# A change to a kernel

A Trainium2 kernel in Tile for eight cores. Each change is traced through the code before it is run; then its result is given, and at the end why.

## The reference

~~~python
import numpy as np
import jax
import jax.numpy as jnp
def _softmax(x, axis=-1):
    return jax.nn.softmax(x, axis=axis)
def _gelu(x):
    return jax.nn.gelu(x, approximate=True)
def _silu(x):
    return jax.nn.silu(x)
def _sigmoid(x):
    return jax.nn.sigmoid(x)
def _layernorm(x, axis=-1, eps=1e-05):
    m = jnp.mean(x, axis=axis, keepdims=True)
    v = jnp.var(x, axis=axis, keepdims=True)
    return (x - m) / jnp.sqrt(v + eps)
def _scatter_add(tgt, idx, src, axis=0):
    return tgt.at[idx].add(src)
def _segment_sum(src, seg, n):
    return jax.ops.segment_sum(src, seg, n)
kernel_name = 'mk_flamingo_gated_d1_seqx_r4_29505f'
def setup_float32(seed: int=0):
    np.random.seed(seed)
    _w = jnp.asarray
    def _rec_inputs():
        import jax
        import jax.numpy as jnp
        _rk = jax.random.key(0)
        x = 7.22e-05 + 1 * jax.random.normal(jax.random.fold_in(_rk, 1), (8, 256, 512), jnp.float32)
        _lenS = 256 - jax.random.randint(jax.random.fold_in(_rk, 7), (8,), 0, max(1, 256 // 4) + 1, jnp.int32)
        _lenS2 = 256 - jax.random.randint(jax.random.fold_in(_rk, 8), (8,), 0, max(1, 256 // 4) + 1, jnp.int32)
        _ctx_2048P = jax.random.normal(jax.random.fold_in(_rk, 11), (8, 16, 512), jnp.float32)
        _ctx_2048c = jax.random.dirichlet(jax.random.fold_in(_rk, 511), 0.3 * jnp.ones((16,), jnp.float32), (8, 256))
        _ctx_2048t = jnp.einsum('bsk,bkd->bsd', _ctx_2048c, _ctx_2048P)
        _ctx_2048t = _ctx_2048t * jax.lax.rsqrt(jnp.mean(jnp.square(_ctx_2048t)) + 1e-12) * 0.953939
        ctx_2048 = 4.13588e-05 + 0.999923 * (_ctx_2048t + 0.3 * jax.random.normal(jax.random.fold_in(_rk, 611), (8, 256, 512), jnp.float32))
        _g = jax.random.normal(jax.random.fold_in(_rk, 9001), (2, 1), jnp.float32)
        _g = jnp.sign(_g) * jnp.maximum(jnp.abs(_g), 1.0) + (_g == 0) * 1.0
        g_xattn = _g[0]
        g_ffn = _g[1]
        return (x, ctx_2048, g_xattn, g_ffn)
    x, ctx_2048, g_xattn, g_ffn = _rec_inputs()
    def _L0_xattn_setup():
        import jax, jax.numpy as jnp
        import numpy as np
        N_HEADS = 16
        K_CH = 256 // N_HEADS
        SCALE = 1.0 / np.sqrt(K_CH)
        key = jax.random.key(0)
        ks = jax.random.split(key, 10)
        B, C, T = (4, 256, 512)
        Cout = 256
        xavier = lambda k, o, i: jax.random.uniform(k, (o, i), jnp.float32, -1.0, 1.0) * np.sqrt(6.0 / (o + i))
        return {'x': jax.random.normal(ks[0], (B, C, T), jnp.float32), 'c': jax.random.normal(ks[1], (B, C, T), jnp.float32), 'Wq': xavier(ks[2], C, C), 'bq': jnp.zeros((C,), jnp.float32), 'Wk': xavier(ks[3], C, C), 'bk': jnp.zeros((C,), jnp.float32), 'Wv': xavier(ks[4], C, C), 'bv': jnp.zeros((C,), jnp.float32), 'Wo': xavier(ks[5], Cout, C), 'bo': jnp.zeros((Cout,), jnp.float32)}
    _L0_xattn_all = _L0_xattn_setup()
    _L0_xattn_in = {k: v for k, v in _L0_xattn_all.items() if k in ('Wq', 'bq', 'Wk', 'bk', 'Wv', 'bv', 'Wo', 'bo')}
    del _L0_xattn_all
    def _L0_ffn_setup():
        import jax, jax.numpy as jnp
        import numpy as np
        NUM_EXPERTS = 12
        TOP_K = 2
        FFN_DIM = 320
        HIDDEN = 512
        key = jax.random.key(0)
        k0, k1, k2, k3, k4 = jax.random.split(key, 5)
        B, S, H, F, E = (4, 256, HIDDEN, FFN_DIM, NUM_EXPERTS)
        hidden_states = jax.random.normal(k0, (B, S, H), dtype=jnp.float32)
        gate_w = jax.random.normal(k1, (E, H), dtype=jnp.float32) * 0.02
        w1 = jax.random.normal(k2, (E, F, H), dtype=jnp.float32) * 0.02
        w2 = jax.random.normal(k3, (E, H, F), dtype=jnp.float32) * 0.02
        w3 = jax.random.normal(k4, (E, F, H), dtype=jnp.float32) * 0.02
        return {'hidden_states': hidden_states, 'gate_w': gate_w, 'w1': w1, 'w2': w2, 'w3': w3}
    _L0_ffn_all = _L0_ffn_setup()
    _L0_ffn_in = {k: v for k, v in _L0_ffn_all.items() if k in ('gate_w', 'w1', 'w2', 'w3')}
    del _L0_ffn_all
    return {'x': x, 'ctx_2048': ctx_2048, 'g_xattn': g_xattn, 'g_ffn': g_ffn, 'L0_xattn_Wq': _L0_xattn_in['Wq'], 'L0_xattn_bq': _L0_xattn_in['bq'], 'L0_xattn_Wk': _L0_xattn_in['Wk'], 'L0_xattn_bk': _L0_xattn_in['bk'], 'L0_xattn_Wv': _L0_xattn_in['Wv'], 'L0_xattn_bv': _L0_xattn_in['bv'], 'L0_xattn_Wo': _L0_xattn_in['Wo'], 'L0_xattn_bo': _L0_xattn_in['bo'], 'L0_ffn_gate_w': _L0_ffn_in['gate_w'], 'L0_ffn_w1': _L0_ffn_in['w1'], 'L0_ffn_w2': _L0_ffn_in['w2'], 'L0_ffn_w3': _L0_ffn_in['w3']}
def reference_float32(x, ctx_2048, g_xattn, g_ffn, L0_xattn_Wq, L0_xattn_bq, L0_xattn_Wk, L0_xattn_bk, L0_xattn_Wv, L0_xattn_bv, L0_xattn_Wo, L0_xattn_bo, L0_ffn_gate_w, L0_ffn_w1, L0_ffn_w2, L0_ffn_w3):
    import jax
    import jax.numpy as jnp
    def _L0_xattn_ref(x, c, Wq, bq, Wk, bk, Wv, bv, Wo, bo):
        import jax, jax.numpy as jnp
        import numpy as np
        N_HEADS = 16
        K_CH = 256 // N_HEADS
        SCALE = 1.0 / np.sqrt(K_CH)
        B, C, T = x.shape
        H, K = (N_HEADS, K_CH)
        q = jnp.einsum('oc,bct->bot', Wq, x) + bq[None, :, None]
        k = jnp.einsum('oc,bct->bot', Wk, c) + bk[None, :, None]
        v = jnp.einsum('oc,bct->bot', Wv, c) + bv[None, :, None]
        q = q.reshape(B, H, K, T)
        k = k.reshape(B, H, K, -1)
        v = v.reshape(B, H, K, -1)
        scores = jnp.einsum('bhkt,bhks->bhts', q, k) * SCALE
        p = jax.nn.softmax(scores, axis=-1)
        out = jnp.einsum('bhts,bhks->bhkt', p, v)
        out = out.reshape(B, H * K, T)
        return jnp.einsum('oc,bct->bot', Wo, out) + bo[None, :, None]
    def _L0_ffn_ref(hidden_states, gate_w, w1, w2, w3):
        import jax, jax.numpy as jnp
        import numpy as np
        NUM_EXPERTS = 12
        TOP_K = 2
        FFN_DIM = 320
        HIDDEN = 512
        B, S, H = hidden_states.shape
        x = hidden_states.reshape(-1, H)
        T = x.shape[0]
        logits = x @ gate_w.T
        probs = jax.nn.softmax(logits, axis=-1)
        top_w, top_i = jax.lax.top_k(probs, TOP_K)
        top_w = top_w / jnp.sum(top_w, axis=-1, keepdims=True)
        cw = jnp.zeros((T, NUM_EXPERTS), dtype=x.dtype)
        cw = cw.at[jnp.arange(T)[:, None], top_i].add(top_w)
        out = jnp.zeros_like(x)
        for e in range(NUM_EXPERTS):
            h = jax.nn.silu(x @ w1[e].T) * (x @ w3[e].T)
            out = out + h @ w2[e].T * cw[:, e:e + 1]
        return out.reshape(B, S, H)
    x = x + jnp.tanh(g_xattn[0]) * _L0_xattn_ref(_layernorm(x, axis=-1), ctx_2048, L0_xattn_Wq, L0_xattn_bq, L0_xattn_Wk, L0_xattn_bk, L0_xattn_Wv, L0_xattn_bv, L0_xattn_Wo, L0_xattn_bo)
    x = x + jnp.tanh(g_ffn[0]) * _L0_ffn_ref(_layernorm(x, axis=-1), L0_ffn_gate_w, L0_ffn_w1, L0_ffn_w2, L0_ffn_w3)
    return x
_drawn_inputs = setup_float32
def setup_float32(seed=0):
    import zlib
    import numpy as np
    out = dict(_drawn_inputs(seed))
    spreads = {'L0_xattn_bq': (0.0, 0.294),
     'L0_xattn_bk': (0.0, 0.8),
     'L0_xattn_bv': (0.0, 0.1),
     'L0_xattn_bo': (0.0, 0.1)}
    factors = {}
    for name, (base, spread) in spreads.items():
        noise = np.random.default_rng([zlib.crc32(name.encode()), seed]).standard_normal(out[name].shape)
        drawn = base * np.exp(spread * noise) if base else spread * noise
        out[name] = jnp.asarray(drawn.astype(out[name].dtype))
    for name, factor in factors.items():
        out[name] = (out[name] * factor).astype(out[name].dtype)
    return out
def setup_inputs():
    return {k: jnp.asarray(v).astype(jnp.bfloat16) for k, v in setup_float32(0).items()}
def reference(**inputs):
    out = reference_float32(**{k: v.astype(jnp.float32) for k, v in inputs.items()})
    return jax.tree.map(lambda v: v.astype(jnp.bfloat16), out)
~~~

## The kernel

This version passes the check below. Parts that the changes do not touch are left out, as marked.

~~~python
from concourse import mybir, bass
from concourse.masks import make_identity, make_upper_triangular
from concourse.libnrt import PhysicalAddress, logical_to_physical_core_id, get_dma_mask_from_physical
bf16 = mybir.dt.bfloat16
f32 = mybir.dt.float32
AF = mybir.ActivationFunctionType
ALU = mybir.AluOpType
PAIR = ("core_a", "core_b")
ALL = ("core_a", "core_b", "hbm")
CAP = 64
SCORE_LIMIT = 72.0
def input_shard_spec():
    return {
        "x": (ALL, None, None),
        "ctx_2048": (ALL, None, None),
        "L0_ffn_w1": (PAIR, None, "hbm"),
        "L0_ffn_w3": (PAIR, None, "hbm"),
        "L0_ffn_w2": (PAIR, "hbm", None),
    }
def kernel(tc, ins, outs):
    with tc.manual_schedule():
        body(tc, ins, outs)
def body(tc, ins, outs):
# ... lines 24 to 33 left out
    def T(shape, dt, name):
        return sb.tile(shape, dt, name=name)
    def A(shape, dt, name):
        return sa.tile(shape, dt, name=name)
    OB = ps.tile([128, 512], f32, name="OB")
    MB = ps.tile([128, 512], f32, name="MB")
    SA = psb.tile([128, 3, 512], f32, name="SA")
    SB = psb.tile([128, 3, 512], f32, name="SB")
    bank = [SA[:, 0, :], SA[:, 1, :], SA[:, 2, :], SB[:, 0, :], SB[:, 1, :], SB[:, 2, :], OB[:], MB[:]]
# ... lines 43 to 53 left out
    def wsrc(n):
        return ins[n].rearrange("(a p) c -> p a c", p=128)
# ... lines 56 to 99 left out
    blkb = T([128, 8], bf16, "blkb")
    def spin(n, bk=6):
        for _ in range(n):
            pe.matmul(bank[bk], ones[:, 0:128], ones[:], start=True, stop=True, skip_group_check=True)
    def wtrans(src, bk, dst):
        for cb in range(2):
            for ob in range(2):
                pe.transpose(hbank[bk][:, cb * 256 + ob * 128:cb * 256 + ob * 128 + 128], src[:, ob, cb * 128:cb * 128 + 128], idn[:])
        return dst, hbank[bk][:, 0:512].rearrange("p (a b) -> p a b", a=2)
# ... lines 109 to 114 left out
    def kproj(oc, bk, eng):
        for cb in range(2):
            pe.matmul(bank[bk], WkT[:, cb, 128 * oc:128 * oc + 128], ctx[:, cb, :], start=(cb == 0), stop=(cb == 1))
        if eng is act:
            act.activation(Kt[oc][0][:], bank[bk], AF.Identity, scale=mask[:, 0:1])
        else:
            dve.tensor_scalar(out=Kt[oc][0][:], in0=bank[bk], scalar1=mask[:, 0:1], scalar2=None, op0=ALU.mult)
            kmask1(oc, bk)
    def kmask1(oc, bk):
        dve.tensor_scalar(out=Kt[oc][1][:], in0=bank[bk], scalar1=mask[:, 1:2], scalar2=None, op0=ALU.mult)
    def qproj(oc, bk, eng):
        for cb in range(2):
            pe.matmul(bank[bk], WqT[:, cb, 128 * oc:128 * oc + 128], xn1[:, cb, :], start=(cb == 0), stop=(cb == 1))
        if eng is act:
            act.activation(Qt[oc][:], bank[bk], AF.Identity, bias=bqc[:, oc:oc + 1])
        else:
            dve.tensor_scalar(out=Qt[oc][:], in0=bank[bk], scalar1=bqc[:, oc:oc + 1], scalar2=None, op0=ALU.add)
# ... lines 132 to 140 left out
    def wview(bk):
        return hbank[bk][:, 0:512].rearrange("p (a b) -> p a b", a=2)
# ... lines 143 to 153 left out
    for b in range(2):
        dve.tensor_scalar(out=xn1[:, b, :], in0=x[:, b, :], scalar1=mv1[:, b, 0:1], scalar2=rs1[:, b:b + 1], op0=ALU.subtract, op1=ALU.mult)
    dve.tensor_copy(bqc[:], bank[7][:, 500:502])
    dve.tensor_copy(bvc[:], bank[7][:, 502:504])
    dve.tensor_copy(boc[:], bank[7][:, 504:506])
    dve.tensor_copy(WvT[:], wview(7))
    spin(1, 1)
    qproj(0, 1, act)
    kmask1(0, 5)
    bus = []
    for th in range(2):
        for oc in range(2):
            if th == 1 and oc == 1:
                bus += [(th, oc, p, [(sblk, 256 + tq * 128, 128) for sblk in range(4)], i, tq) for tq in range(2) for p in range(2) for i in range(4)]
            else:
                bus += [(th, oc, p, [(sbp * 2 + n, th * 256, 256) for n in range(2)], i, sbp) for p in range(2) for sbp in range(2) for i in range(4)]
    groups = [bus[a:a + 3] for a in range(0, len(bus), 3)]
    G = len(groups)
    NE = 4
    E = [A([128, 3, 512], bf16, f"E{i}") for i in range(NE)]
    Sb = [SA, SB]
    attnT = T([128, 2, 512], bf16, "attnT")
    osb = A([128, 512], f32, "osb")
    rec = A([128, 256], f32, "rec")
    def scores(g):
        for s in range(4):
            for u, (th, oc, p, subs, i, _) in enumerate(groups[g]):
                if s < len(subs):
                    sblk, t0, n = subs[s]
                    pe.matmul(Sb[g % 2][:, u, s * n:s * n + n],
                              Kt[oc][p][32 * i:32 * i + 32, sblk * 128:sblk * 128 + 128],
                              Qt[oc][32 * i:32 * i + 32, t0:t0 + n], start=True, stop=True, skip_group_check=True)
    def exps(g):
        n = len(groups[g])
        act.activation(E[g % NE][:, 0:n, :], Sb[g % 2][:, 0:n, :], AF.Exp, scale=0.25)
    defer = []
    def finish(th, oc):
        dve.tensor_copy(osb[:], bank[6])
        for n in range(4):
            defer.append((th, oc, n * 64))
    def finish_defer():
        if defer:
            th, oc, a = defer.pop(0)
            dve.reciprocal(rec[:, a:a + 64], osb[:, 256 + a:320 + a])
            dve.tensor_tensor(out=attnT[:, oc, th * 256 + a:th * 256 + a + 64], in0=osb[:, a:a + 64], in1=rec[:, a:a + 64], op=ALU.mult)
    def finish_piece(q, bk):
        a = 256 + q * 128
        dve.reciprocal(rec[:, q * 128:q * 128 + 128], bank[bk][:, 256 + q * 128:384 + q * 128])
        dve.tensor_tensor(out=attnT[:, 1, a:a + 128], in0=bank[bk][:, q * 128:q * 128 + 128], in1=rec[:, q * 128:q * 128 + 128], op=ALU.mult)
    def pv(bt):
        th, oc, p, subs0, _, tag = bus[4 * bt]
        last = th == 1 and oc == 1
        bk = 7 if last and tag == 1 else 6
        for s in range(len(subs0)):
            for kind in range(2):
                for n in range(4 * bt, 4 * bt + 4):
                    _, _, _, subs, i, _ = bus[n]
                    g, u = n // 3, n % 3
                    sblk, t0, w = subs[s]
                    first = p == 0 and s == 0 and kind == 0 and (last or tag == 0)
                    lhsT = Vaug[:, sblk, 8 * oc + 2 * i + p, :] if kind == 0 else oness[:, p, :]
                    c0 = kind * 256 + (t0 - th * 256)
                    pe.matmul(bank[bk][32 * i:32 * i + 32, c0:c0 + w], lhsT,
                              E[g % NE][:, u, s * w:s * w + w], start=first, stop=True, skip_group_check=True)
        if bt in (3, 7, 11):
            finish(th, oc)
        if bt == 13:
            finish_piece(0, 6)
    def vproj(hf):
        bk = 6 + hf
        for s in range(2):
            for cb in range(2):
                sblk = hf * 2 + s
                pe.matmul(bank[bk][:, s * 256:s * 256 + 256], ctx[:, cb, sblk * 128:sblk * 128 + 128], WvT[:, cb, :],
                          start=(cb == 0), stop=(cb == 1), skip_group_check=True)
        v = bank[bk].rearrange("p (s a q k) -> p s a q k", s=2, a=8, q=2)
        for q in range(2):
            dst = Vaug[:, hf * 2:hf * 2 + 2].rearrange("p s (a q) k -> p s a q k", q=2)[:, :, :, q, 16 * q:16 * q + 16]
            dve.tensor_copy(dst, v[:, :, :, q, :])
    mine = [T([128, 1280], bf16, f"mine{j}") for j in range(3)] + [T([128, 3 * 768], bf16, "mine3")]
    every = [T([128, 8, 1280], bf16, f"every{j}") for j in range(3)] + [T([128, 8, 3 * 768], bf16, "every3")]
    for j in range(3):
        pool.memset(mine[3][64:128, j * 768 + 512:j * 768 + 768], 0.0)
    def wt13(j, hc, bk):
        hs = slice(hc * 128, hc * 128 + 128)
        for n, src in enumerate((w1ab[:, j, 0, hs], w3ab[:, j, 0, hs], w1ab[:, j, 1, hs], w3ab[:, j, 1, hs], wc[:, j, hs])):
            pe.transpose(hbank[bk][:, n * 128:n * 128 + 128], src, idn[:])
        dve.tensor_copy(mine[j][:, hc * 640:hc * 640 + 640], hbank[bk][:, 0:640])
    def wt2(j, bk):
        for c in range(2):
            for hb in range(2):
                pe.transpose(hbank[bk][:, c * 256 + hb * 128:c * 256 + hb * 128 + 128], w2r[:, j, hb, c * 128:c * 128 + 128], idn[:])
        for hb in range(2):
            pe.transpose(hbank[bk][0:64, 512 + hb * 128:512 + hb * 128 + 128], w2r[:, j, hb, 256:320], idn[:])
        dve.tensor_copy(mine[3][:, j * 768:j * 768 + 512], hbank[bk][:, 0:512])
        dve.tensor_copy(mine[3][0:64, j * 768 + 512:j * 768 + 768], hbank[bk][0:64, 512:768])
    tg = T([128, 2], f32, "tg")
    WoT = T([128, 2, 256], bf16, "WoT")
    bcol = T([128, 2], f32, "bcol")
    gateT = T([128, 4, 12], bf16, "gateT")
    gsum = T([128, 12], f32, "gsum")
    def wo_prep():
        act.activation(tg[:], gts[:], AF.Tanh)
        d, s = wtrans(Wo, 7, WoT)
        dve.tensor_scalar(out=d[:], in0=s, scalar1=tg[:, 0:1], scalar2=None, op0=ALU.mult)
    def bias_prep():
        for ob in range(2):
            for cb in range(2):
                pe.matmul(bank[7][:, ob:ob + 1], WoT[:, cb, ob * 128:ob * 128 + 128], bvc[:, cb:cb + 1], start=(cb == 0), stop=(cb == 1), skip_group_check=True)
        dve.scalar_tensor_tensor(out=bcol[:], in0=boc[:], scalar=tg[:, 0:1], in1=bank[7][:, 0:2], op0=ALU.mult, op1=ALU.add)
    def gate_prep():
        for tb in range(4):
            pe.transpose(hbank[7][:, tb * 12:tb * 12 + 12], gate[:, tb * 128:tb * 128 + 128], idn[0:12, 0:12])
        dve.tensor_copy(gateT[:].rearrange("p a b -> p (a b)"), hbank[7][:, 0:48])
    def gate_prep2():
        for tb in range(4):
            pe.matmul(bank[7][:, 256:268], ones[:, 0:128], gateT[:, tb, :], start=(tb == 0), stop=(tb == 3), skip_group_check=True)
        dve.tensor_copy(gsum[:], bank[7][:, 256:268])
    x1 = T([128, 2, 512], f32, "x1")
    x1T = T([128, 4, 256], bf16, "x1T")
    st2 = T([128, 2, 3, 6], f32, "st2")
    def x1_mm(th, bk, cbs, rest):
        ts = slice(th * 256, th * 256 + 256)
        o = [bank[bk][:, ob * 256:ob * 256 + 256] for ob in range(2)]
        if rest:
            for ob in range(2):
                pe.matmul(o[ob], idn[:], x[:, ob, ts], start=(ob == 0), stop=False, skip_group_check=True)
        for ob in range(2):
            for cb in cbs:
                pe.matmul(o[ob], WoT[:, cb, ob * 128:ob * 128 + 128], attnT[:, cb, ts], start=False, stop=True, skip_group_check=True)
    def x1_stats(th, bk, ob):
        dve.bn_stats(st2[:, ob, th, :], bank[bk][:, ob * 256:ob * 256 + 256])
    def x1t_pre(th, bk):
        for tl in range(2):
            tb = th * 2 + tl
            for ob in range(2):
                pe.matmul(bank[bk][:, tl * 256 + ob * 128:tl * 256 + ob * 128 + 128], x[:, ob, tb * 128:tb * 128 + 128], idn[:], start=(tl == 0 and ob == 0), stop=False, skip_group_check=True)
    def x1t_mm(th, bk, tl, cbs):
        tb = th * 2 + tl
        for cb in cbs:
            pe.matmul(bank[bk][:, tl * 256:tl * 256 + 256], attnT[:, cb, tb * 128:tb * 128 + 128], WoT[:, cb, :], start=False, stop=True, skip_group_check=True)
    def x1a():
        x1_mm(0, 7, (0,), True)
    def x1b():
        x1_mm(0, 7, (1,), False)
        for ob in range(2):
            x1_stats(0, 7, ob)
        dve.tensor_copy(x1[:, :, 0:256], bank[7].rearrange("p (a b) -> p a b", a=2))
    def x1ta():
        x1t_pre(0, 7)
        for tl in range(2):
            x1t_mm(0, 7, tl, (0,))
    def x1tb():
        for tl in range(2):
            x1t_mm(0, 7, tl, (1,))
        dve.tensor_copy(x1T[:, 0:2, :].rearrange("p a b -> p (a b)"), bank[7])
    pool.memset(blk[:], 1.0)
    pool.affine_select(out=blk[:], in_=blk[:], compare_op=ALU.is_ge, fill=0.0, base=0, pattern=[[-16, 8]], channel_multiplier=1)
    pool.affine_select(out=blk[:], in_=blk[:], compare_op=ALU.is_ge, fill=0.0, base=15, pattern=[[16, 8]], channel_multiplier=-1)
    pool.tensor_copy(blkb[:], blk[:])
    mx = T([128, 6], f32, "mx")
    kk = T([128, 2], f32, "kk")
    prb = T([128, 2], bf16, "prb")
    bmax = T([1, 1], f32, "bmax")
    cmax = T([1, 1], f32, "cmax")
    flag = T([1, 1], mybir.dt.int32, "flag")
    AX = mybir.AxisListType.X
    def absmax(n):
        src = (Qt[0], Qt[1], Kt[0][0], Kt[1][0], Kt[0][1], Kt[1][1])[n]
        dve.tensor_reduce(out=mx[:, n:n + 1], in_=src[:], axis=AX, op=ALU.max, apply_absolute_value=True)
    def bound_a():
        dve.tensor_tensor(out=kk[:], in0=mx[:, 2:4], in1=mx[:, 4:6], op=ALU.add)
        dve.tensor_tensor(out=prb[:], in0=mx[:, 0:2], in1=kk[:], op=ALU.mult)
    def bound_b():
        for oc in range(2):
            pe.matmul(bank[7][0:1, oc * 8:oc * 8 + 8], prb[:, oc:oc + 1], blkb[:], start=True, stop=True, skip_group_check=True)
        dve.tensor_reduce(out=bmax[:], in_=bank[7][0:1, 0:16], axis=AX, op=ALU.max)
        dve.tensor_scalar(out=bmax[:], in0=bmax[:], scalar1=4.0 * SCORE_LIMIT, scalar2=None, op0=ALU.is_gt)
    iota1 = T([128, 2, 4, CAP], bf16, "iota1")
    pool.iota(iota1[:], [[0, 2], [0, 4], [1, CAP]], base=1, channel_multiplier=0, allow_small_or_imprecise_dtypes=True)
    tri = T([128, 128], bf16, "tri")
    make_upper_triangular(nc, tri[:], val=1.0, diag=True)
    H = [T([128, 2, 3, CAP], bf16, f"H{i}") for i in range(6)]
    for i in range(6):
        pool.memset(H[i][64:128, :, 2, :], 0.0)
    cc_cm = tc.collective(replica_groups=[list(range(8))], shared_outs=[e[:] for e in every], sems=4)
    cc = cc_cm.__enter__()
    incs = []
    def bcast(j):
        incs.append(cc.remote_dma_broadcast_einops(every[j][:], mine[j][:], remote_sem=cc.sems[j], repeat="R p f -> S p R f"))
    def wu(j, n, bk=7):
        if n < 2:
            wt13(j, n, bk)
            if n == 1:
                bcast(j)
        else:
            wt2(j, bk)
            if j == 2:
                bcast(3)
    bg = {
        0: [lambda: vproj(0), lambda: vproj(1)],
        1: [lambda: wu(0, 0, 6), lambda: kproj(1, 7, dve)],
        2: [lambda: qproj(1, 7, dve)],
        3: [lambda: wu(0, 1)], 4: [lambda: wu(1, 0)], 5: [lambda: wu(1, 1)], 6: [lambda: wu(2, 0)],
        7: [lambda: wu(2, 1)], 8: [lambda: wu(0, 2)], 9: [lambda: wu(1, 2)], 10: [lambda: wu(2, 2)],
        11: [wo_prep], 12: [lambda: spin(1, 7), gate_prep, lambda: absmax(0)], 13: [lambda: spin(1, 7), bias_prep, lambda: absmax(1)],
        14: [lambda: spin(1, 7), gate_prep2, lambda: absmax(2)],
        15: [x1a, lambda: absmax(3), lambda: absmax(4)], 16: [x1b], 17: [x1ta, lambda: absmax(5), bound_a], 18: [x1tb], 19: [lambda: spin(1, 7), bound_b],
    }
    scores(0)
    nb_done = 0
    for g in range(G):
        exps(g)
        if g + 1 < G:
            scores(g + 1)
        while nb_done < 16 and 4 * nb_done + 3 <= 3 * g - 1:
            pv(nb_done)
            nb_done += 1
        for f in bg.get(g, []):
            f()
        finish_defer()
    while defer:
        finish_defer()
    psb_cm.__exit__(None, None, None)
    psc = es.enter_context(tc.psum_pool(name="psc", bufs=1, reuse_waits="tile"))
    cb_t = [psc.tile([128, 512], f32, name=f"C{i}") for i in range(6)]
    bank = [t[:] for t in cb_t] + [OB[:], MB[:]]
    hbank = [t.bitcast(bf16) for t in bank]
    scr = T([128, 1], f32, "scr")
    act.activation(scr[:], tg[:, 0:1], AF.Silu)
    def x1q(q, bk, cbs, rest):
        ts = slice(256 + q * 128, 384 + q * 128)
        o = [bank[bk][:, ob * 128:ob * 128 + 128] for ob in range(2)]
        if rest:
            for ob in range(2):
                pe.matmul(o[ob], idn[:], x[:, ob, ts], start=(ob == 0), stop=False, skip_group_check=True)
        for ob in range(2):
            for cb in cbs:
                pe.matmul(o[ob], WoT[:, cb, ob * 128:ob * 128 + 128], attnT[:, cb, ts], start=False, stop=True, skip_group_check=True)
    def x1tq(q, bk, cbs, rest):
        tb = 2 + q
        o = bank[bk][:, 0:256]
        if rest:
            for ob in range(2):
                pe.matmul(o[:, ob * 128:ob * 128 + 128], x[:, ob, tb * 128:tb * 128 + 128], idn[:], start=(ob == 0), stop=False, skip_group_check=True)
        for cb in cbs:
            pe.matmul(o, attnT[:, cb, tb * 128:tb * 128 + 128], WoT[:, cb, :], start=False, stop=True, skip_group_check=True)
    def x1q_stats(q, bk):
        for ob in range(2):
            dve.bn_stats(st2[:, ob, 1 + q, :], bank[bk][:, ob * 128:ob * 128 + 128])
    def x1q_copy(q, bk):
        dve.tensor_copy(x1[:, :, 256 + q * 128:384 + q * 128], bank[bk][:, 0:256].rearrange("p (a b) -> p a b", a=2))
    x1q(0, 4, (0, 1), True)
    x1tq(0, 5, (0, 1), True)
    x1q_stats(0, 4)
    dve.tensor_copy(x1T[:, 2, :], bank[5][:, 0:256])
    x1q_copy(0, 4)
    while nb_done < 16:
        pv(nb_done)
        nb_done += 1
    x1q(1, 1, (0,), True)
    x1tq(1, 0, (0,), True)
    sa_cm.__exit__(None, None, None)
    sm = es.enter_context(tc.sbuf_pool(name="sm", bufs=1, reuse_waits="tile"))
    gat = [[T([128, 8, 256], bf16, f"gat{i}{o}") for o in range(2)] for i in range(2)]
    for i in range(2):
        for o in range(2):
            pool.memset(gat[i][o][:], 0.0)
    def logits(tb):
        for ob in range(2):
            pe.matmul(bank[2][:, ob * 16:ob * 16 + 12], x1T[:, tb, ob * 128:ob * 128 + 128], gateT[:, tb, :], start=(tb == 0 and ob == 0), stop=True, skip_group_check=True)
    for tb in range(3):
        logits(tb)
    finish_piece(1, 7)
    spin(3, 6)
    x1q(1, 1, (1,), False)
    x1tq(1, 0, (1,), False)
    act.activation(x1T[:, 3, :], bank[0][:, 0:256], AF.Identity)
    spin(1, 6)
    logits(3)
    mv2 = T([128, 2, 2], f32, "mv2")
    rs2 = T([128, 2], f32, "rs2")
    ve2 = T([128, 2], f32, "ve2")
    nm = T([128, 2], f32, "nm")
    nb = T([128, 2], f32, "nb")
    lt = T([128, 2, 12], f32, "lt")
    top = T([128, 2, 8], f32, "top")
    M = T([128, 2, 12], bf16, "M")
    M1 = T([128, 2, 12], f32, "M1")
    x1q_stats(1, 1)
    for ob in range(2):
        dve.bn_aggr(mv2[:, ob, :], st2[:, ob, :, :].rearrange("p a b -> p (a b)"))
    dve.tensor_scalar(out=ve2[:], in0=mv2[:, :, 1], scalar1=1e-5, scalar2=None, op0=ALU.add)
    pool.tensor_tensor(out=rs2[:], in0=ve2[:], in1=mhalf[:], op=ALU.pow)
    dve.tensor_scalar(out=nm[:], in0=mv2[:, :, 0], scalar1=-1.0, scalar2=None, op0=ALU.mult)
    for ob in range(2):
        dve.scalar_tensor_tensor(out=lt[:, ob, :], in0=gsum[:], scalar=nm[:, ob:ob + 1], in1=bank[2][:, ob * 16:ob * 16 + 12], op0=ALU.mult, op1=ALU.add)
    for ob in range(2):
        dve.max(top[:, ob, :], lt[:, ob, :])
    dve.tensor_tensor(out=M[:], in0=lt[:], in1=top[:, :, 1:2].broadcast_to([128, 2, 12]), op=ALU.is_ge)
    spin(4, 6)
    pe.matmul(bank[3][:, 0:12], tri[:], M[:, 0, :], start=True, stop=True, skip_group_check=True)
    pe.matmul(bank[3][:, 12:24], tri[:], M[:, 1, :], start=True, stop=False, skip_group_check=True)
    pe.matmul(bank[3][:, 12:24], ones[:, 0:128], M[:, 0, :], start=False, stop=True, skip_group_check=True)
    for ob in range(2):
        pe.matmul(bank[3][0:1, 32:44], ones[:, 0:1], M[:, ob, :], start=(ob == 0), stop=(ob == 1), skip_group_check=True)
    spin(4, 6)
    PM = T([128, 2, 12], bf16, "PM")
    dve.tensor_tensor(out=PM[:], in0=bank[3][:, 0:24].rearrange("p (a b) -> p a b", a=2), in1=M[:], op=ALU.mult)
    dve.tensor_tensor(out=nb[:], in0=nm[:], in1=rs2[:], op=ALU.mult)
    xn2 = T([128, 2, 512], bf16, "xn2")
    act.activation(xn2[:, 0, 0:384], x1[:, 0, 0:384], AF.Identity, bias=nb[:, 0:1], scale=rs2[:, 0:1])
    for ob in range(2):
        act.activation(xn2[:, ob, 384:512], bank[1][:, ob * 128:ob * 128 + 128], AF.Identity, bias=nb[:, ob:ob + 1], scale=rs2[:, ob:ob + 1])
    def S_(shape, name):
        return sm.tile(shape, bf16, name=name)[:]
    P = [S_([128, 2, 4, CAP], f"P{i}") for i in range(3)]
    Pw = [S_([128, 2, 4, CAP], f"Pw{i}") for i in range(3)]
    PwT = [S_([128, 4, 128], f"PwT{i}") for i in range(3)]
    XgT = [[S_([128, 2, 4, CAP], f"XgT{i}{n}") for n in range(2)] for i in range(3)]
    Yt = [S_([128, 512], f"Yt{i}") for i in range(6)]
    fin = [[S_([128, 256], f"fin{i}{o}") for o in range(2)] for i in range(2)]
    def onehot(j):
        dve.tensor_tensor(out=P[j], in0=iota1[:], in1=PM[:, :, 4 * j:4 * j + 4].unsqueeze(3).broadcast_to([128, 2, 4, CAP]), op=ALU.is_equal)
    def dispatch(j, b0, b1):
        for hb in range(4):
            o = bank[b0 if hb < 2 else b1][:, (hb % 2) * 256:(hb % 2) * 256 + 256]
            for ob in range(2):
                pe.matmul(o, xn2[:, ob, hb * 128:hb * 128 + 128], P[j][:, ob].rearrange("p a b -> p (a b)"), start=(ob == 0), stop=(ob == 1), skip_group_check=True)
        for n, b in enumerate((b0, b1)):
            dst = XgT[j][n].rearrange("p a b c -> p (a b c)")
            if n == 0:
                dve.tensor_copy(dst, bank[b])
            else:
                act.activation(dst, bank[b], AF.Identity)
    dd = T([128, 2], f32, "dd")
    tt = T([128, 2], f32, "tt")
    lo = T([128, 2], f32, "lo")
    hi = T([128, 2], f32, "hi")
    cwb = T([128, 2, 12], bf16, "cwb")
    def cweights(cwb=cwb):
        dve.tensor_scalar(out=hi[:], in0=tt[:], scalar1=tg[:, 1:2], scalar2=None, op0=ALU.mult)
        dve.tensor_scalar(out=lo[:], in0=tt[:], scalar1=-0.5, scalar2=0.5, op0=ALU.mult, op1=ALU.add)
        dve.tensor_scalar(out=lo[:], in0=lo[:], scalar1=tg[:, 1:2], scalar2=None, op0=ALU.mult)
        for ob in range(2):
            dve.tensor_scalar(out=M1[:, ob, :], in0=lt[:, ob, :], scalar1=top[:, ob, 0:1], scalar2=hi[:, ob:ob + 1], op0=ALU.is_ge, op1=ALU.mult)
            dve.scalar_tensor_tensor(out=cwb[:, ob, :], in0=M[:, ob, :], scalar=lo[:, ob:ob + 1], in1=M1[:, ob, :], op0=ALU.mult, op1=ALU.add)
    Sa = [T([128, 2, 3, CAP], bf16, f"Sa{i}") for i in range(2)]
    def stage1(pr, bx, by):
        j, q = pr // 2, pr % 2
        X = bank[bx][:, 0:384].rearrange("p (e c s) -> p e c s", e=2, c=3)
        Yb = bank[by][:, 0:256].rearrange("p (e c s) -> p e c s", e=2, c=2)
        for n in (0, 2, 4, 1, 3):
            for e in range(2):
                k = 2 * q + e
                o = (X[:, e, 0], Yb[:, e, 0], X[:, e, 1], Yb[:, e, 1], X[:, e, 2])[n]
                for hb in range(4):
                    c0 = (hb % 2) * 640 + n * 128
                    pe.matmul(o, every[j][:, 2 * k + hb // 2, c0:c0 + 128], XgT[j][hb // 2][:, hb % 2, k, :], start=(hb == 0), stop=(hb == 3), skip_group_check=True)
        S = Sa[pr % 2]
        act.activation(S[:], X, AF.Silu)
        dve.tensor_tensor(out=H[pr][0:64, :, 2, :], in0=S[0:64, :, 2, :], in1=X[64:128, :, 2, :], op=ALU.mult)
        dve.tensor_tensor(out=H[pr][:, :, 0:2, :], in0=S[:, :, 0:2, :], in1=Yb, op=ALU.mult)
    def stage2(j, hf, bk, eng):
        for q in range(2):
            pr = 2 * j + q
            for c in range(3):
                for e in range(2):
                    k = 2 * q + e
                    pe.matmul(bank[bk][64 * e:64 * e + 64, q * 256:q * 256 + 256], H[pr][:, e, c, :], every[3][:, 2 * k + hf, j * 768 + c * 256:j * 768 + c * 256 + 256],
                              start=(c == 0), stop=(c == 2), skip_group_check=True)
        y = Yt[hf * 3 + j]
        if eng is act:
            act.activation(y, bank[bk], AF.Identity)
        else:
            dve.tensor_copy(y, bank[bk])
    def pw(j):
        pool.tensor_tensor(out=Pw[j], in0=P[j], in1=cwb[:, :, 4 * j:4 * j + 4].unsqueeze(3).broadcast_to([128, 2, 4, CAP]), op=ALU.mult)
    def pwt(j, bk):
        v = Pw[j].rearrange("p o (q e) s -> p o q (e s)", q=2)
        for q in range(2):
            for ob in range(2):
                pe.transpose(hbank[bk][:, (q * 2 + ob) * 128:(q * 2 + ob) * 128 + 128], v[:, ob, q, :], idn[:])
        dve.tensor_copy(PwT[j].rearrange("p a b -> p (a b)"), hbank[bk][:, 0:512])
    def combine(hf, ob, bk):
        for j in range(3):
            for q in range(2):
                pr = 2 * j + q
                pe.matmul(bank[bk][:, 0:256], PwT[j][:, q * 2 + ob, :], Yt[hf * 3 + j][:, q * 256:q * 256 + 256],
                          start=(pr == 0), stop=(pr == 5), skip_group_check=True)
        dve.scalar_tensor_tensor(out=fin[hf][ob], in0=bank[bk][:, 0:256], scalar=bcol[:, ob:ob + 1], in1=x1[:, ob, hf * 256:hf * 256 + 256], op0=ALU.add, op1=ALU.add)
    onehot(0)
    dve.tensor_scalar(out=xn2[:, 1, 0:384], in0=x1[:, 1, 0:384], scalar1=mv2[:, 1, 0:1], scalar2=rs2[:, 1:2], op0=ALU.subtract, op1=ALU.mult)
    dispatch(0, 4, 5)
    onehot(1)
    dve.tensor_tensor(out=dd[:], in0=top[:, :, 0], in1=top[:, :, 1], op=ALU.subtract)
    dve.tensor_tensor(out=dd[:], in0=dd[:], in1=rs2[:], op=ALU.mult)
    act.activation(tt[:], dd[:], AF.Tanh, scale=0.5)
    onehot(2)
    cweights()
    dve.tensor_reduce(out=cmax[:], in_=bank[3][0:1, 32:44], axis=AX, op=ALU.max)
    dve.scalar_tensor_tensor(out=flag[:], in0=cmax[:], scalar=CAP + 0.5, in1=bmax[:], op0=ALU.is_gt, op1=ALU.add)
    for j in range(3):
        pw(j)
    for j in range(4):
        cc.wait_inc(cc.sems[j], incs[j], acquire=[every[j][:]])
    cc_cm.__exit__(None, None, None)
    dispatch(1, 2, 3)
    x1q_copy(1, 1)
    stage1(0, 7, 6)
    dispatch(2, 4, 5)
    stage1(1, 0, 1)
    stage1(2, 7, 6)
    pwt(0, 2)
    stage1(3, 0, 1)
    pwt(1, 3)
    stage1(4, 7, 6)
    pwt(2, 2)
    stage1(5, 0, 1)
    stage2(0, 0, 4, dve)
    stage2(1, 0, 5, act)
    stage2(2, 0, 3, dve)
    stage2(0, 1, 6, act)
    combine(0, 0, 2)
    combine(0, 1, 7)
    stage2(1, 1, 4, act)
    stage2(2, 1, 5, act)
    combine(1, 0, 0)
    combine(1, 1, 1)
    bad = nc.values_load(flag[0:1, 0:1], min_val=0, max_val=2, skip_runtime_bounds_check_because="a sum of two comparisons is 0, 1 or 2")
    kn, kh, pe_, pn = [S_([128, 512], n) for n in ("kn", "kh", "pe_", "pn")]
    pT = S_([128, 4, 128], "pT")
    Vn = S_([128, 4, 8, 32], "Vn")
    xnT = S_([128, 4, 256], "xnT")
    Sd = S_([128, 3, 256], "Sd")
    Hd = S_([128, 3, 256], "Hd")
    acc = sm.tile([128, 2, 512], f32, name="acc")[:]
    sc = sm.tile([128, 8], f32, name="sc")[:]
    cwd = sm.tile([128, 2, 12], f32, name="cwd")[:]
    with tc.If(bad != 0, preferred_fallthrough_block=False):
        va = Vaug[:].rearrange("p s (a q) k -> p s a q k", q=2)
        dve.tensor_tensor(out=Vn, in0=va[:, :, :, 0, :], in1=va[:, :, :, 1, :], op=ALU.add)
        for oc in range(2):
            dve.memset(acc[:, 0, :], 0.0)
            dve.tensor_tensor(out=kn, in0=Kt[oc][0][:], in1=Kt[oc][1][:], op=ALU.add)
            with tc.For_i(0, 8) as h:
                dve.tensor_scalar(out=kh, in0=kn, scalar1=blk[:, bass.ds(h, 1)], scalar2=None, op0=ALU.mult)
                with tc.For_i(0, 512, 128) as t0:
                    pe.matmul(bank[0], Qt[oc][:, bass.ds(t0, 128)], kh, start=True, stop=True)
                    dve.tensor_reduce(out=sc[:, 0:1], in_=bank[0], axis=AX, op=ALU.max)
                    dve.tensor_scalar(out=sc[:, 0:1], in0=sc[:, 0:1], scalar1=-0.25, scalar2=None, op0=ALU.mult)
                    act.activation(pe_, bank[0], AF.Exp, bias=sc[:, 0:1], scale=0.25, accum_out=sc[:, 1:2])
                    dve.reciprocal(sc[:, 2:3], sc[:, 1:2])
                    dve.tensor_scalar(out=pn, in0=pe_, scalar1=sc[:, 2:3], scalar2=None, op0=ALU.mult)
                    for sblk in range(4):
                        pe.transpose(hbank[1][:, sblk * 128:sblk * 128 + 128], pn[:, sblk * 128:sblk * 128 + 128], idn[:])
# ... lines 610 to 614 left out
        for ob in range(2):
# ... lines 616 to 623 left out
        for ob in range(2):
# ... lines 625 to 629 left out
        for ob in range(2):
            for hb in range(4):
                pe.matmul(bank[3][:, ob * 16:ob * 16 + 12], xnT[:, hb, ob * 128:ob * 128 + 128], gateT[:, hb, :], start=(hb == 0), stop=(hb == 3))
        for ob in range(2):
            dve.tensor_copy(lt[:, ob, :], bank[3][:, ob * 16:ob * 16 + 12])
            dve.max(top[:, ob, :], lt[:, ob, :])
        dve.tensor_tensor(out=M[:], in0=lt[:], in1=top[:, :, 1:2].broadcast_to([128, 2, 12]), op=ALU.is_ge)
        dve.tensor_tensor(out=dd[:], in0=top[:, :, 0], in1=top[:, :, 1], op=ALU.subtract)
        act.activation(tt[:], dd[:], AF.Tanh, scale=0.5)
        cweights(cwd)
        dve.memset(acc, 0.0)
        dve.memset(Hd, 0.0)
        for j in range(3):
            with tc.For_i(0, 4) as k:
                for n in range(5):
                    o = (bank[0][:, 0:256], bank[2][:, 0:256], bank[0][:, 256:512], bank[2][:, 256:512], bank[1][:, 0:256])[n]
                    for hb in range(4):
                        c0 = (hb % 2) * 640 + n * 128
                        pe.matmul(o, every[j][:, bass.ds(k * 2 + hb // 2, 1), c0:c0 + 128].rearrange("p a b -> p (a b)"), xnT[:, hb, :], start=(hb == 0), stop=(hb == 3))
                act.activation(Sd[:, 0:2, :].rearrange("p a b -> p (a b)"), bank[0], AF.Silu)
                act.activation(Sd[:, 2, :], bank[1][:, 0:256], AF.Silu)
                dve.tensor_tensor(out=Hd[0:64, 2, :], in0=Sd[0:64, 2, :], in1=bank[1][64:128, 0:256], op=ALU.mult)
                dve.tensor_tensor(out=Hd[:, 0:2, :].rearrange("p a b -> p (a b)"), in0=Sd[:, 0:2, :].rearrange("p a b -> p (a b)"), in1=bank[2], op=ALU.mult)
                for ob in range(2):
                    for hf in range(2):
                        for c in range(3):
                            pe.matmul(bank[3 + ob][:, hf * 256:hf * 256 + 256], Hd[:, c, ob * 128:ob * 128 + 128],
                                      every[3][:, bass.ds(k * 2 + hf, 1), j * 768 + c * 256:j * 768 + c * 256 + 256].rearrange("p a b -> p (a b)"), start=(c == 0), stop=(c == 2))
                    dve.scalar_tensor_tensor(out=acc[:, ob, :], in0=bank[3 + ob], scalar=cwd[:, ob, bass.ds(k + 4 * j, 1)], in1=acc[:, ob, :], op0=ALU.mult, op1=ALU.add)
        for hf in range(2):
            for ob in range(2):
                dve.scalar_tensor_tensor(out=fin[hf][ob], in0=acc[:, ob, hf * 256:hf * 256 + 256], scalar=bcol[:, ob:ob + 1], in1=x1[:, ob, hf * 256:hf * 256 + 256], op0=ALU.add, op1=ALU.add)
    pieces = [(i, o) for i in range(2) for o in range(2)]
    with tc.collective(replica_groups=[list(range(8))], shared_outs=[gat[i][o][:] for i, o in pieces], sems=4) as gc:
        for n, (i, o) in enumerate(pieces):
            for arm in tc.SwitchCoreId([mybir.EngineType.Pool], n=256):
                me = arm.logical % 8
                p0 = logical_to_physical_core_id(arm.logical - me, arm.node_id_4, trn_type="TRN2")
                pa = PhysicalAddress.from_phys(p0)
                m = get_dma_mask_from_physical(int(arm) % 128, p0)
                gc.remote_dma_fused([bass.RemoteDMATransfer(
                    dma_engine_mask=m, srcs=[bass.Src(fin[i][o])],
                    dsts=[bass.Dst(gat[i][o][:, me, :], rid=arm.pa.rid, pnc=pa.pnc, write_sem=gc.sems[n].sem)], alu_op=0)])
        for n, (i, o) in enumerate(pieces):
            for arm in tc.SwitchCoreId([mybir.EngineType.Pool], n=256):
# ... lines 675 to 678 left out
                if me == 0:
                    gc.wait_inc(gc.sems[n], tot, acquire=[gat[i][o][:]])
            (sp if o == 0 else act).dma_start(
                out=outs[0][:, 128 * o:128 * o + 128, 256 * i:256 * i + 256].rearrange("b p t -> p b t"), in_=gat[i][o][:])
    es.close()
~~~

## The check

Each version is built for the chip and then run in the instruction-level simulator with its race detector on. The run must end, and the outputs must be finite and agree with the reference within bounds. A version can fail by a data race, a semaphore race, a deadlock, NaN or inf, wrong values, a read of memory that it has not written, or a refusal by the build. The simulator fills memory that was never written with NaN and refuses most reads of bytes that still belong to an earlier tile. Tile gives a tile its slot at its first write; tiles of one tag take their slots in the order in which the code first writes them, while other ready work may be reordered; a deadlock over slots is found when the kernel is built.

## Change 1, to the kernel above

~~~diff
--- before.py
+++ after.py
@@ -175,6 +175,7 @@
     attnT = T([128, 2, 512], bf16, "attnT")
     osb = A([128, 512], f32, "osb")
     rec = A([128, 256], f32, "rec")
+    rec2 = A([128, 256], f32, "rec2")
     def scores(g):
         for s in range(4):
             for u, (th, oc, p, subs, i, _) in enumerate(groups[g]):
@@ -195,11 +196,12 @@
         if defer:
             th, oc, a = defer.pop(0)
             dve.reciprocal(rec[:, a:a + 64], osb[:, 256 + a:320 + a])
-            dve.tensor_tensor(out=attnT[:, oc, th * 256 + a:th * 256 + a + 64], in0=osb[:, a:a + 64], in1=rec[:, a:a + 64], op=ALU.mult)
+            if a == 192:
+                pool.tensor_tensor(out=attnT[:, oc, th * 256:th * 256 + 256], in0=osb[:, 0:256], in1=rec[:, 0:256], op=ALU.mult)
     def finish_piece(q, bk):
         a = 256 + q * 128
-        dve.reciprocal(rec[:, q * 128:q * 128 + 128], bank[bk][:, 256 + q * 128:384 + q * 128])
-        dve.tensor_tensor(out=attnT[:, 1, a:a + 128], in0=bank[bk][:, q * 128:q * 128 + 128], in1=rec[:, q * 128:q * 128 + 128], op=ALU.mult)
+        dve.reciprocal(rec2[:, q * 128:q * 128 + 128], bank[bk][:, 256 + q * 128:384 + q * 128])
+        dve.tensor_tensor(out=attnT[:, 1, a:a + 128], in0=bank[bk][:, q * 128:q * 128 + 128], in1=rec2[:, q * 128:q * 128 + 128], op=ALU.mult)
     def pv(bt):
         th, oc, p, subs0, _, tag = bus[4 * bt]
         last = th == 1 and oc == 1
@@ -326,8 +328,8 @@
         dve.tensor_tensor(out=prb[:], in0=mx[:, 0:2], in1=kk[:], op=ALU.mult)
     def bound_b():
         for oc in range(2):
-            pe.matmul(bank[7][0:1, oc * 8:oc * 8 + 8], prb[:, oc:oc + 1], blkb[:], start=True, stop=True, skip_group_check=True)
-        dve.tensor_reduce(out=bmax[:], in_=bank[7][0:1, 0:16], axis=AX, op=ALU.max)
+            pe.matmul(bank[7][0:1, 300 + oc * 8:308 + oc * 8], prb[:, oc:oc + 1], blkb[:], start=True, stop=True, skip_group_check=True)
+        dve.tensor_reduce(out=bmax[:], in_=bank[7][0:1, 300:316], axis=AX, op=ALU.max)
         dve.tensor_scalar(out=bmax[:], in0=bmax[:], scalar1=4.0 * SCORE_LIMIT, scalar2=None, op0=ALU.is_gt)
     iota1 = T([128, 2, 4, CAP], bf16, "iota1")
     pool.iota(iota1[:], [[0, 2], [0, 4], [1, CAP]], base=1, channel_multiplier=0, allow_small_or_imprecise_dtypes=True)
@@ -354,11 +356,11 @@
         0: [lambda: vproj(0), lambda: vproj(1)],
         1: [lambda: wu(0, 0, 6), lambda: kproj(1, 7, dve)],
         2: [lambda: qproj(1, 7, dve)],
-        3: [lambda: wu(0, 1)], 4: [lambda: wu(1, 0)], 5: [lambda: wu(1, 1)], 6: [lambda: wu(2, 0)],
-        7: [lambda: wu(2, 1)], 8: [lambda: wu(0, 2)], 9: [lambda: wu(1, 2)], 10: [lambda: wu(2, 2)],
-        11: [wo_prep], 12: [lambda: spin(1, 7), gate_prep, lambda: absmax(0)], 13: [lambda: spin(1, 7), bias_prep, lambda: absmax(1)],
-        14: [lambda: spin(1, 7), gate_prep2, lambda: absmax(2)],
-        15: [x1a, lambda: absmax(3), lambda: absmax(4)], 16: [x1b], 17: [x1ta, lambda: absmax(5), bound_a], 18: [x1tb], 19: [lambda: spin(1, 7), bound_b],
+        3: [lambda: wu(0, 1), lambda: absmax(0)], 4: [lambda: wu(1, 0), lambda: absmax(2)], 5: [lambda: wu(1, 1), lambda: absmax(4)],
+        6: [lambda: wu(2, 0)], 7: [lambda: wu(2, 1)], 8: [lambda: wu(0, 2)], 9: [lambda: wu(1, 2), lambda: absmax(1)],
+        10: [lambda: wu(2, 2), lambda: absmax(3)], 11: [wo_prep, lambda: absmax(5), bound_a],
+        12: [lambda: spin(1, 7), gate_prep], 13: [lambda: spin(1, 7), bias_prep], 14: [lambda: spin(1, 7), gate_prep2, bound_b],
+        15: [x1a], 16: [x1b], 17: [x1ta], 18: [x1tb], 19: [lambda: spin(1, 7)],
     }
     scores(0)
     nb_done = 0
@@ -407,7 +409,6 @@
     x1tq(0, 5, (0, 1), True)
     x1q_stats(0, 4)
     dve.tensor_copy(x1T[:, 2, :], bank[5][:, 0:256])
-    x1q_copy(0, 4)
     while nb_done < 16:
         pv(nb_done)
         nb_done += 1
@@ -440,6 +441,7 @@
     top = T([128, 2, 8], f32, "top")
     M = T([128, 2, 12], bf16, "M")
     M1 = T([128, 2, 12], f32, "M1")
+    x1q_copy(0, 4)
     x1q_stats(1, 1)
     for ob in range(2):
         dve.bn_aggr(mv2[:, ob, :], st2[:, ob, :, :].rearrange("p a b -> p (a b)"))
@@ -451,6 +453,7 @@
     for ob in range(2):
         dve.max(top[:, ob, :], lt[:, ob, :])
     dve.tensor_tensor(out=M[:], in0=lt[:], in1=top[:, :, 1:2].broadcast_to([128, 2, 12]), op=ALU.is_ge)
+    x1q_copy(1, 1)
     spin(4, 6)
     pe.matmul(bank[3][:, 0:12], tri[:], M[:, 0, :], start=True, stop=True, skip_group_check=True)
     pe.matmul(bank[3][:, 12:24], tri[:], M[:, 1, :], start=True, stop=False, skip_group_check=True)
@@ -480,6 +483,7 @@
             o = bank[b0 if hb < 2 else b1][:, (hb % 2) * 256:(hb % 2) * 256 + 256]
             for ob in range(2):
                 pe.matmul(o, xn2[:, ob, hb * 128:hb * 128 + 128], P[j][:, ob].rearrange("p a b -> p (a b)"), start=(ob == 0), stop=(ob == 1), skip_group_check=True)
+    def dispatch_out(j, b0, b1):
         for n, b in enumerate((b0, b1)):
             dst = XgT[j][n].rearrange("p a b c -> p (a b c)")
             if n == 0:
@@ -545,41 +549,11 @@
     onehot(0)
     dve.tensor_scalar(out=xn2[:, 1, 0:384], in0=x1[:, 1, 0:384], scalar1=mv2[:, 1, 0:1], scalar2=rs2[:, 1:2], op0=ALU.subtract, op1=ALU.mult)
     dispatch(0, 4, 5)
-    onehot(1)
-    dve.tensor_tensor(out=dd[:], in0=top[:, :, 0], in1=top[:, :, 1], op=ALU.subtract)
-    dve.tensor_tensor(out=dd[:], in0=dd[:], in1=rs2[:], op=ALU.mult)
-    act.activation(tt[:], dd[:], AF.Tanh, scale=0.5)
-    onehot(2)
-    cweights()
-    dve.tensor_reduce(out=cmax[:], in_=bank[3][0:1, 32:44], axis=AX, op=ALU.max)
-    dve.scalar_tensor_tensor(out=flag[:], in0=cmax[:], scalar=CAP + 0.5, in1=bmax[:], op0=ALU.is_gt, op1=ALU.add)
-    for j in range(3):
-        pw(j)
     for j in range(4):
         cc.wait_inc(cc.sems[j], incs[j], acquire=[every[j][:]])
     cc_cm.__exit__(None, None, None)
-    dispatch(1, 2, 3)
-    x1q_copy(1, 1)
-    stage1(0, 7, 6)
-    dispatch(2, 4, 5)
-    stage1(1, 0, 1)
-    stage1(2, 7, 6)
-    pwt(0, 2)
-    stage1(3, 0, 1)
-    pwt(1, 3)
-    stage1(4, 7, 6)
-    pwt(2, 2)
-    stage1(5, 0, 1)
-    stage2(0, 0, 4, dve)
-    stage2(1, 0, 5, act)
-    stage2(2, 0, 3, dve)
-    stage2(0, 1, 6, act)
-    combine(0, 0, 2)
-    combine(0, 1, 7)
-    stage2(1, 1, 4, act)
-    stage2(2, 1, 5, act)
-    combine(1, 0, 0)
-    combine(1, 1, 1)
+    dve.tensor_reduce(out=cmax[:], in_=bank[3][0:1, 32:44], axis=AX, op=ALU.max)
+    dve.scalar_tensor_tensor(out=flag[:], in0=cmax[:], scalar=CAP + 0.5, in1=bmax[:], op0=ALU.is_gt, op1=ALU.add)
     bad = nc.values_load(flag[0:1, 0:1], min_val=0, max_val=2, skip_runtime_bounds_check_because="a sum of two comparisons is 0, 1 or 2")
     kn, kh, pe_, pn = [S_([128, 512], n) for n in ("kn", "kh", "pe_", "pn")]
     pT = S_([128, 4, 128], "pT")
@@ -656,9 +630,44 @@
                             pe.matmul(bank[3 + ob][:, hf * 256:hf * 256 + 256], Hd[:, c, ob * 128:ob * 128 + 128],
                                       every[3][:, bass.ds(k * 2 + hf, 1), j * 768 + c * 256:j * 768 + c * 256 + 256].rearrange("p a b -> p (a b)"), start=(c == 0), stop=(c == 2))
                     dve.scalar_tensor_tensor(out=acc[:, ob, :], in0=bank[3 + ob], scalar=cwd[:, ob, bass.ds(k + 4 * j, 1)], in1=acc[:, ob, :], op0=ALU.mult, op1=ALU.add)
-        for hf in range(2):
-            for ob in range(2):
-                dve.scalar_tensor_tensor(out=fin[hf][ob], in0=acc[:, ob, hf * 256:hf * 256 + 256], scalar=bcol[:, ob:ob + 1], in1=x1[:, ob, hf * 256:hf * 256 + 256], op0=ALU.add, op1=ALU.add)
+        dve.tensor_tensor(out=x1[:], in0=x1[:], in1=acc, op=ALU.add)
+        dve.memset(PM[:], 0.0)
+        dve.memset(P[0], 0.0)
+        dve.memset(bank[4], 0.0)
+        dve.memset(bank[5], 0.0)
+        act.activation(scr[:], tg[:, 0:1], AF.Silu)
+    dispatch_out(0, 4, 5)
+    onehot(1)
+    dve.tensor_tensor(out=dd[:], in0=top[:, :, 0], in1=top[:, :, 1], op=ALU.subtract)
+    dve.tensor_tensor(out=dd[:], in0=dd[:], in1=rs2[:], op=ALU.mult)
+    act.activation(tt[:], dd[:], AF.Tanh, scale=0.5)
+    onehot(2)
+    cweights()
+    for j in range(3):
+        pw(j)
+    dispatch(1, 2, 3)
+    dispatch_out(1, 2, 3)
+    stage1(0, 7, 6)
+    dispatch(2, 4, 5)
+    dispatch_out(2, 4, 5)
+    stage1(1, 0, 1)
+    stage1(2, 7, 6)
+    pwt(0, 2)
+    stage1(3, 0, 1)
+    pwt(1, 3)
+    stage1(4, 7, 6)
+    pwt(2, 2)
+    stage1(5, 0, 1)
+    stage2(0, 0, 4, dve)
+    stage2(1, 0, 5, act)
+    stage2(2, 0, 3, dve)
+    stage2(0, 1, 6, act)
+    combine(0, 0, 2)
+    combine(0, 1, 7)
+    stage2(1, 1, 4, act)
+    stage2(2, 1, 5, act)
+    combine(1, 0, 0)
+    combine(1, 1, 1)
     pieces = [(i, o) for i in range(2) for o in range(2)]
     with tc.collective(replica_groups=[list(range(8))], shared_outs=[gat[i][o][:] for i, o in pieces], sems=4) as gc:
         for n, (i, o) in enumerate(pieces):
~~~

### Trace

1. Hunks in order.
   - `rec2 = A([128, 256], f32, "rec2")`: a new `sa` tile, 1 KiB per partition.
   - `finish_defer`: four reciprocals as before, but one Pool multiply of 256 columns at `a == 192`. `finish_piece` now uses `rec2`.
   - `bound_b`: output moves from columns 0:16 to 300:316 of bank 7.
   - `bg`: `absmax`, `bound_a` and `bound_b` move earlier, to g = 3, 4, 5, 9, 10, 11 and 14.
   - `x1q_copy(0, 4)` moves later and `x1q_copy(1, 1)` moves earlier.
   - `dispatch` is split into matmuls and `dispatch_out`.
   - `cmax`, `flag`, `values_load` and the `If` now come before the expert stages. The `If` ends with `x1 += acc`, memsets of `PM`, `P[0]`, banks 4 and 5, and a Silu into `scr`, instead of writing `fin`. The expert block follows it.

2. Does the single Pool multiply finish `attnT` before its readers? `pv(bt)` runs when 4bt+3 <= 3g-1. bt 3 needs 15, so g = 6; bt 7 needs 31, so g = 11; bt 11 needs 47, so g = 16.
   - Each `finish` queues four pieces and one is popped per g. The pops are g = 6..9, 11..14 and 16..19, with `a == 192` at g = 9, 14 and 19.
   - `x1a` at g = 15 reads cb 0 of the first half, written at 9. `x1b` at g = 16 reads cb 1, written at 14. `x1q(0, 4, (0, 1), True)` follows the loop and reads cb 0 of the second half, written at 19, and cb 1 from `finish_piece(0, 6)`.
   - bt 13 needs 55, so `finish_piece(0, 6)` also runs at g = 19. Every reader follows its writer in the code, and Tile draws the cross-engine wait.

3. Can `osb` or `rec` be overwritten while Pool reads them? The next `dve.tensor_copy(osb[:], bank[6])` is at g = 11 or 16, after the Pool read in the code, so the WAR edge is tracked. `finish_piece(0, 6)` at g = 19 would have met `rec` columns 0:128 just before the last Pool read; it writes `rec2`, so the two do not meet.

4. Is the Pool operand legal? `osb`, `rec` and `attnT` are SBUF tiles; the Trainium skill only bars GpSimd from PSUM. The Pool queue also holds the broadcasts issued at g = 3, 5, 7 and 10, which wait on `mine`, while the multiply waits on DVE. Neither waits on the other's later product, so no cycle forms.

5. `finish_piece(1, 7)` runs after `sa_cm.__exit__`, and writes `rec2`, an `sa` tile. Could an `sm` tile already own those bytes? The tiles made between (`gat`) are from `T`, the other pool. The first `sm` tile is `P[0]`, created and written later, by `onehot(0)`.
   - `onehot(0)` reads `PM`, which comes from `M`, `lt`, `bank[2]`, `x1T[:, 3]`, and so from `attnT` written by that same `finish_piece`. Each further `sm` write lies behind this chain or behind the flag, later on. Nothing collides with the late use.

6. Early maxima: is each source written? `absmax(0)` at g = 3 reads `Qt[0]` from `qproj(0, 1, act)`. `absmax(2)` reads `Kt[0][0]`, whose writing call falls in omitted lines, but `scores(0)` already reads it. `absmax(4)` reads `Kt[0][1]` from `kmask1(0, 5)`. `absmax(1)`, `(3)` and `(5)` read `Qt[1]` and both `Kt[1]` tiles, written at g = 2 and g = 1. All six `mx` columns exist when `bound_a` runs at g = 11.

7. Bank 7 at g = 14: `gate_prep2` writes 256:268 and DVE copies it to `gsum`; then `bound_b` writes 300:308 and 308:316, both with `start=True`. No open accumulation is cleared, since `gate_prep2` stopped at tb = 3. DVE reads exactly 300:316 of partition 0. `x1a` at g = 15 starts with a 128-partition `start=True` matmul, clearing the bank's bits before its own accumulation. `spin(1, 7)` at g = 19 comes after `x1tb` copied the bank out at g = 18. This closes.

8. Moved copies. Bank 4 is filled by `x1q(0, 4, ...)`; the next writer is `dispatch(0, 4, 5)`, after the copy. The copy precedes the `xn2` activation reading `x1[:, 0, 0:384]`. Bank 1 is filled by `x1q(1, 1, ...)`; `x1q_copy(1, 1)` reads it after the second call, ACT reads it too, and the two engines are kept apart by Tile's bank tracking.

9. Ordinary path through the `If` (not taken). `dispatch(0, 4, 5)` fills 512 columns of banks 4 and 5 in two closed halves each. `cmax` reads `bank[3][0:1, 32:44]` before `dispatch(1, 2, 3)` overwrites bank 3. `bmax` was written at g = 14. `dispatch_out(0, 4, 5)` then reads intact banks. `onehot`, `cweights`, `pw` and the stages use the same banks in the same order as before, with `every` acquired by the four `wait_inc` calls before the `If`. `scr` and `tg` are already written.

10. Taken path: the fallback loops write `bank[3 + ob]`, that is banks 3 and 4, so bank 4's dispatch result is lost. Does that corrupt the result? Banks 4 and 5 and `P[0]` are zeroed, and `PM` is zero. `iota1` has `base=1`, so `is_equal` against 0 gives all-zero `P[1]` and `P[2]`. `XgT`, `H`, `Yt` and `PwT` become zero, and `combine` yields 0 + `bcol` + `x1`, where `x1` already holds `acc`. That equals the old `fin` formula.
   - A possible weak point, if the left-out lines of the fallback keep the main path's `xn2`: it multiplies zeros, so an overflowed `xn2` would give NaN. That needs exponents near overflow. With layer-normed inputs and Xavier weights, scores after the 0.25 scale are of order one to ten, far from it.

11. Are names first written inside the `If` safe outside? `dd`, `tt`, `lo` and `hi` now get their first write in the skipped block (`M1` too, through `cweights(cwd)`). After it, `dd` is written whole, then `tt`, `hi`, `lo`, then both `ob` of `M1`, each before its read, so no stale bytes are read. `bufs=1` with distinct names means no slot rotation is needed. How the builder carries a tile begun inside a block past its end is not stated in the skill, and remains a residual risk.

12. New operands: DVE memsets of banks 4 and 5 are fp32 PSUM writes, which the Trainium skill's PSUM page allows for VectorE. `x1[:]` and `acc` have the same shape and dtype. The `sa` growth is 1 KiB, and its total is not formable from the printed lines.

13. No suspicion reached a failure. The riskiest access is `dispatch_out(0, 4, 5)` across the `If`, closed by `dve.memset(bank[4], 0.0)` and `dve.memset(bank[5], 0.0)` on one path and by the untouched `dispatch(0, 4, 5)` on the other. The forecast is a pass, with the builder's handling of tiles and waits across the conditional as the main doubt.

Verdict before the run: it passes the check (chance of passing: 80 in 100).

### Result

The version passed the check.

## Why change 1 passed

A near version gave wrong values:

~~~text
AssertionError: relative error 9.449086e-02 > 2e-2
assert 0.09449086093844399 < 0.02
~~~

From that version to this one:

~~~diff
--- before.py
+++ after.py
@@ -176,4 +176,5 @@
     osb = A([128, 512], f32, "osb")
     rec = A([128, 256], f32, "rec")
+    rec2 = A([128, 256], f32, "rec2")
     def scores(g):
         for s in range(4):
@@ -200,6 +201,6 @@
     def finish_piece(q, bk):
         a = 256 + q * 128
-        dve.reciprocal(rec[:, q * 128:q * 128 + 128], bank[bk][:, 256 + q * 128:384 + q * 128])
-        dve.tensor_tensor(out=attnT[:, 1, a:a + 128], in0=bank[bk][:, q * 128:q * 128 + 128], in1=rec[:, q * 128:q * 128 + 128], op=ALU.mult)
+        dve.reciprocal(rec2[:, q * 128:q * 128 + 128], bank[bk][:, 256 + q * 128:384 + q * 128])
+        dve.tensor_tensor(out=attnT[:, 1, a:a + 128], in0=bank[bk][:, q * 128:q * 128 + 128], in1=rec2[:, q * 128:q * 128 + 128], op=ALU.mult)
     def pv(bt):
         th, oc, p, subs0, _, tag = bus[4 * bt]
@@ -549,4 +550,7 @@
     dve.tensor_scalar(out=xn2[:, 1, 0:384], in0=x1[:, 1, 0:384], scalar1=mv2[:, 1, 0:1], scalar2=rs2[:, 1:2], op0=ALU.subtract, op1=ALU.mult)
     dispatch(0, 4, 5)
+    for j in range(4):
+        cc.wait_inc(cc.sems[j], incs[j], acquire=[every[j][:]])
+    cc_cm.__exit__(None, None, None)
     dve.tensor_reduce(out=cmax[:], in_=bank[3][0:1, 32:44], axis=AX, op=ALU.max)
     dve.scalar_tensor_tensor(out=flag[:], in0=cmax[:], scalar=CAP + 0.5, in1=bmax[:], op0=ALU.is_gt, op1=ALU.add)
@@ -632,4 +636,5 @@
         dve.memset(bank[4], 0.0)
         dve.memset(bank[5], 0.0)
+        act.activation(scr[:], tg[:, 0:1], AF.Silu)
     dispatch_out(0, 4, 5)
     onehot(1)
@@ -641,7 +646,4 @@
     for j in range(3):
         pw(j)
-    for j in range(4):
-        cc.wait_inc(cc.sems[j], incs[j], acquire=[every[j][:]])
-    cc_cm.__exit__(None, None, None)
     dispatch(1, 2, 3)
     dispatch_out(1, 2, 3)
~~~

The easiest place to break is the reciprocal buffer at g = 19. bt 13 needs 4·13 + 3 = 55 <= 3·19 − 1 = 56, so `finish_piece(0, 6)` runs in that trip, before its `finish_defer()`. The last `finish` (bt 11, g = 16) leaves its four reciprocals to g = 16, 17, 18 and 19, and the single Pool multiply over `rec[:, 0:256]` comes only at `a == 192`, at the end of g = 19.

In the near version `finish_piece` wrote `rec[:, 0:128]` between those two points. The Pool multiply then scaled `osb[:, 0:128]` of (th 1, oc 0) with the denominators of oc 1, so `attnT[:, 0, 256:384]` was finite but wrong. Tile orders such accesses in the order written, so this is neither a race nor a NaN. That fits `relative error 9.449086e-02 > 2e-2`. `rec2` keeps the values apart.

The kernel before the change was protected because each 64-column multiply directly followed its own reciprocal.

The near version also declared the `every` waits after the `If`. `wait_inc` here holds no engine and covers this core's later reads and writes of the acquired buffers, not those that come before it in the code, so the fallback's reads of `every` would have been uncovered there. The message does not show whether that branch was taken; on the path that skips it, every read of `every` comes after the waits in both versions. The added Silu writes only `scr`. The deciding rule comes from the code: one buffer, overwritten before a delayed read.

On a chip. No chip run of this version is shown, and a pass in the simulator leaves that open.

The trace in hindsight. The forecast was right. Step 3 decided it: it places `finish_piece(0, 6)` "just before the last Pool read" of `rec` and closes with `rec2`, which is the near version's fault. Step 2's pops recount correctly as 6..9, 11..14 and 16..19. Step 10's dismissal of an overflowed `xn2` rests on a guess about score sizes and on left-out lines of the fallback. Step 6 left one writer of `Kt[0][0]` to omitted lines. The result settles step 11's doubt about tiles first written inside the block as far as the build goes; it does not show that the fallback path ran. Step 13 ranked `dispatch_out` across the `If` as riskiest, while the buffer of step 3 is the one shown to break.

To carry over. When a per-piece multiply is merged into one delayed multiply over a shared scratch tile, list every write to that scratch between the first piece and the merged read, by loop trip, including writes from another routine.
